# Transformer layer: windowed attention followed by routed and shared expert feed-forward

A Trainium2 kernel in raw Bass, and a series of changes to it. Each change is traced through the code, then its result is given.

The kernel handles tokens in groups of 256, four attention blocks of 64 queries to a group, with one instruction program per engine and orderings between engines written as semaphore counts. In the main sweep the tensor engine computes projections, scores, transposes and router logits into PSUM, while the scalar and vector engines copy them out and split fp32 values into high and low parts. The Pool engine computes reciprocal standard deviations, picks the slots of each token's chosen experts, and scatters normalised rows from the four-place buffer `z` to `z_slots` by indirect DMA, 64 counts of `s_sc` per group. A second phase runs the routed experts over tiles of gathered rows. The shared experts' sums are added into `xs` by `accumulate`, and `combined` adds the routed rows group by group.

## The inputs

The reference program's inputs, by name, type and shape:

~~~text
L0_attn_hidden: float32 [4, 1024, 256]
L0_attn_Wq: float32 [256, 256]
L0_attn_Wk: float32 [256, 256]
L0_attn_Wv: float32 [256, 256]
L0_attn_Wo: float32 [256, 256]
L0_ffn_gate_w: float32 [8, 256]
L0_ffn_lb_bias: float32 [8]
L0_ffn_expert_gate_w: float32 [8, 128, 256]
L0_ffn_expert_up_w: float32 [8, 128, 256]
L0_ffn_expert_down_w: float32 [8, 256, 128]
L0_ffn_shared_gate_w: float32 [256, 256]
L0_ffn_shared_up_w: float32 [256, 256]
L0_ffn_shared_down_w: float32 [256, 256]
~~~

## The kernel

This version passes the check below. Parts that the changes do not touch are left out, as marked.

~~~python
from contextlib import ExitStack
import concourse.bass as bass
from concourse import mybir
F32 = mybir.dt.float32
F32R = mybir.dt.float32r
I32 = mybir.dt.int32
BF16 = mybir.dt.bfloat16
ALU = mybir.AluOpType
ACT = mybir.ActivationFunctionType
AX = mybir.AxisListType
P = 128
D = 256
KT = D // P
H, HD = 16, 16
WIN = 64
GT = 256
TPG = GT // P
BPG = GT // WIN
HPT = P // HD
QH = HPT // 2
E = 8
EI = 128
MASKED = -1.0e30
EPS = 1e-5
K = 2
ZR = D + 2
def expert_tiles(T):
    return -(-((K * T + E * (P - 1)) // P) // 8) * 8
def constants(T):
    at, c = {}, 0
    for name, n in (("token", T // P), ("before", P), ("region", E), ("expert", E), ("lower", E * E),
                    ("upto", E * E), ("tile_rows", T // P), ("tile", expert_tiles(T)), ("choice", K), ("quad", HPT // 2), ("index", 1)):
        at[name] = (c, n)
        c += n
    return at, c
def layer(nc, x, wqkvo, wgate, bias, wffn, identity, consts, out):
    T = x.shape[0]
    NT = T // P
    NG = T // GT
    GPB = 1024 // GT
    XC = 8
    NS = wffn.shape[1] - E
    NTS = expert_tiles(T)
    REGION = T + P
    GA = 5
    NU = 3
    NW = E + NS
    at, NCONST = constants(T)
    with ExitStack() as ctx:
        def sb(name, shape, dt=F32):
            return ctx.enter_context(nc.sbuf_tensor(name, shape, dt))
        def sem(name):
            return ctx.enter_context(nc.semaphore(name))
        def f(ap):
            return ap.bitcast(F32)
        xs = sb("xs", [P, NT, D])
# ... lines 57 to 70 left out
        pvs = sb("pvs", [P, 2 * KT * WIN])
        rden = sb("rden", [P, HPT])
        o = sb("o", [P, P])
        qs = sb("qs", [P, KT * GT])
        oT = sb("oT", [P, 2, 2, BPG, WIN], F32R)
        z = sb("z", [P, GPB, TPG, ZR])
        zT = sb("zT", [P, 2, KT, GT], F32R)
        graw = sb("graw", [P, KT, E])
        wG = sb("wG", [P, 2, KT, 2, E], F32R)
        stats = sb("stats", [P, 2, TPG, 6])
        mv = sb("mv", [P, 2, TPG, 2])
        rstd = sb("rstd", [P, 2, TPG])
        mhalf, epsb = sb("mhalf", [P, TPG]), sb("epsb", [P, TPG])
        identf = sb("identf", [P, P])
        identb = sb("identb", [P, P], BF16)
        window_mask = sb("window_mask", [P, P], BF16)
        mask_first = sb("mask_first", [P, P], BF16)
        onesf = sb("onesf", [P, P])
        logits = sb("logits", [P, NT, E])
        biasb = sb("biasb", [P, E])
        wraw_of = sb("wraw_of", [P, 2, 6 * P])
        cst = sb("cst", [P, NCONST])
        before = sb("before", [P, P], BF16)
        onesb = sb("onesb", [P, P], BF16)
        cmp_gt, cmp_eq = sb("cmp_gt", [P, TPG, E, E]), sb("cmp_eq", [P, TPG, E, E])
# ... lines 96 to 113 left out
        ps = ctx.enter_context(nc.psum_tensor("ps", [P, 8, 512], F32))
        S = [ps[:, 2 * i:2 * i + 2, :] for i in range(2)]
# ... lines 116 to 124 left out
        NY = len(ya)
# ... lines 126 to 133 left out
        def const(name):
            return cst[:, at[name][0]:at[name][0] + at[name][1]]
        s_zt = [sem(f"zT_loaded_{i}") for i in range(5)]
        zt_places = [flat.rearrange("p (a k c) -> p a k c", a=2, k=KT) for flat in (
            wAflat[:, 2560:3584], yT[:, :, :, :].rearrange("p a k c -> p (a k c)"), wAflat[:, 1024:2048],
            oT[:, :, :, :, :].rearrange("p a k b c -> p (a k b c)"), zT[:, :, :, :].rearrange("p a k c -> p (a k c)"))]
        zt_order = [g % 2 for g in range(GA)] + [(g - GA) % 5 for g in range(GA, NG)]
        zt_of = [(zt_places[n], s_zt[n], 16 * (zt_order[:g].count(n) + 1)) for g, n in enumerate(zt_order)]
        PV, RT, BANK_A, BANK_B = 4, 5, 6, 7
        unit_banks = (0, 1, BANK_A)
        pv = ps[:, PV, 0:2 * KT * WIN].rearrange("p (r q) -> p r q", r=2 * KT)
        pvT = ps[:, PV, 2 * KT * WIN:2 * KT * WIN + KT * P].rearrange("p (h d) -> p h d", h=HPT)
        o_T = ps[:, PV, 0:P]
        s_x = [sem(f"x_loaded_{i}") for i in range(XC)]
        s_x0 = sem("first_x_loaded")
        s_w2 = sem("weights_vo_loaded")
        s_masks, s_bd2 = sem("masks_ready"), sem("first_q_by_other_heads")
        s_w = sem("weights_loaded")
        s_id, s_const = sem("identity_loaded"), sem("constants_loaded")
        s_wf = [sem(f"ffn_weights_loaded_{i}") for i in range(2)]
        s_pool = sem("pool_setup")
        s_setup = sem("constants_ready")
        s_v1 = sem("first_keys_zeroed")
        s_pad = sem("padding_zeroed")
        s_wA = sem("attention_weights_split")
        s_wAl = sem("attention_weights_lo")
        s_bn = [sem(f"bn_stats_{i}_ready") for i in range(2)]
        s_st = [sem(f"mean_var_{i}_ready") for i in range(2)]
        s_ve = [sem(f"var_eps_{i}_ready") for i in range(2)]
        s_rs = [sem(f"rstd_{i}_ready") for i in range(2)]
        s_yz = [sem("y_ready"), sem("z_ready")]
        s_yTp, s_yTh, s_yTl = sem("yT_in_psum"), sem("yT_hi"), sem("yT_lo")
        s_qp, s_qs, s_bd = sem("q_in_psum"), sem("q_copied"), sem("q_by_heads")
        s_kp, s_k = sem("k_in_psum"), sem("k_copied")
        s_vp, s_v = sem("v_in_psum"), sem("v_copied")
        s_halo = sem("key_halo_copied")
        s_S, s_R, s_RT = sem("scores_in_psum"), sem("block_maxima"), sem("maxima_transposed")
        s_nm, s_nh, s_nl = sem("neg_max"), sem("neg_max_hi"), sem("neg_max_lo")
        s_mr = [sem("mrow_loaded_0"), sem("mrow_loaded_1")]
        s_M, s_P = sem("scores_shifted"), sem("probs_ready")
        s_pv, s_pvc, s_pvT = sem("pv_in_psum"), sem("pv_copied"), sem("pv_by_queries")
        s_rc, s_o, s_oTp = sem("reciprocals"), sem("o_ready"), sem("oT_in_psum")
# ... lines 176 to 202 left out
        z_slots = nc.dram_tensor("z_slots", (E * REGION + P, ZR), F32, kind="Internal").ap()
        y_rows = nc.dram_tensor("y_rows", (K * T, D), F32, kind="Internal").ap()
        zT_dram = nc.dram_tensor("zT_scratch", (NG, P, 2 * KT * GT), F32, kind="Internal").ap()
        def wait_apart(eng, s, value):
            if not isinstance(value, int):
                value = eng.to_reg(value)
                eng.wait_ge(s_w, 16)
            eng.wait_ge(s, value)
        def after(eng, s, value):
            if not isinstance(value, int) or value > 0:
                eng.wait_ge(s, value)
        def weights_at(w):
            return (w + E) % NW
        def sweep(eng, step, prologue, epilogue):
# ... lines 217 to 219 left out
            epilogue()
        def sweep_tiles(eng, tile, begin=None):
            def eight(q, first, last):
                if begin:
                    begin(q)
# ... lines 225 to 228 left out
        def later(q, m, d):
            return 8 * q + m + d, q + (m + d) // 8, (m + d) % 8
        XPC = NT // XC
        with nc.Block() as block:
            @block.sync
            def _(eng):
# ... lines 235 to 243 left out
                def load_x(i):
                    eng.dma_start(xs[:, i * XPC:(i + 1) * XPC, :],
                                  xv[:, i * XPC:(i + 1) * XPC, :]).then_inc(s_x[i], 16)
# ... lines 247 to 250 left out
                def load_weights(w):
                    after(eng, s_wFl, 2 * (w - 1))
                    eng.dma_start(wraw_of[:, w % 2, :], wffn[:, weights_at(w), :]).then_inc(s_wf[w % 2], 16)
                load_weights(0)
                load_weights(1)
                eng.dma_start(wD[:, :, :], wffn[:, E:E + NS, 4 * P:6 * P]).then_inc(s_wD, 16)
                def load_mrow(b, pb):
                    for part, ready in enumerate((s_nh, s_nl)):
# ... lines 259 to 261 left out
                def store_zt(G):
# ... lines 263 to 265 left out
                    eng.dma_start(dst, f(zT[:, :, :, :]).rearrange("p a k c -> p (a k c)")).then_inc(s_zst, 16)
                def step(g, turn, place, par, old, ahead):
                    for n in range(BPG):
                        if ahead or n < BPG - 1:
                            load_mrow(BPG * g + n + 1, (n + 1) % 2)
                        if n == 1 and 4 <= g < NW + 2:
                            load_weights(g - 2)
                        if n == 1 and old >= 2:
                            store_zt(g - 2)
# ... lines 275 to 277 left out
                def epilogue():
                    eng.wait_ge(s_S, BPG * NG)
                    eng.wait_ge(s_zst, 32)
                    for g in range(2):
# ... lines 282 to 291 left out
                for e in range(E):
                    row = eng.snap(fill_regs[e], min_val=0, max_val=E * REGION - P)
                    eng.dma_start(z_slots[bass.ds(row, P), :], fill[:, :]).then_inc(s_fill, 16)
                eng.dma_start(z_slots[E * REGION:E * REGION + P, :], fill[:, :]).then_inc(s_fill, 16)
                eng.wait_ge(s_fill, 16 * (E + 1))
                for c in range(GPB):
                    eng.wait_ge(s_sc[c], 64 * NG // GPB)
                eng.wait_ge(s_tab, 1)
                row_regs = [eng.alloc_register(f"row_{m}") for m in range(8)]
                def rows_of(q):
                    eng.load(row_regs, tile_row[0:1, bass.ds(8 * q, 8)])
                def load_rows(q8, m8, first, last):
                    t, q, m = later(q8, m8, 0)
                    row = eng.snap(row_regs[m8], min_val=0, max_val=E * REGION)
                    after(eng, s_T, t - 7)
                    after(eng, s_ds, t - 7)
                    eng.dma_start(zin[:, m, :], z_slots[bass.ds(row, P), :]).then_inc(s_zin[m], 16)
                sweep_tiles(eng, load_rows, rows_of)
                yv = y_rows.rearrange("(t p j) d -> p t (j d)", p=P, j=K)
# ... lines 311 to 325 left out
            def _(eng):
                count = [0]
                def chain(ins):
                    count[0] += 1
                    ins.then_inc(s_pool, 1)
                    eng.wait_ge(s_pool, count[0])
                chain(eng.memset(mhalf[:, :], -0.5))
                chain(eng.memset(epsb[:, :], EPS))
                def rstd_of(which, value):
                    eng.wait_ge(s_st[which], TPG * value)
                    eng.tensor_tensor(rstd[:, which, :], mv[:, which, :, 1], epsb[:, :], ALU.add).then_inc(s_ve[which], 1)
                    eng.wait_ge(s_ve[which], value)
                    eng.tensor_tensor(rstd[:, which, :], rstd[:, which, :], mhalf[:, :], ALU.pow).then_inc(s_rs[which], 1)
                eng.memset(shift[:, :, :], 0.0).then_inc(s_pad, 1)
                eng.memset(rmax[:, :, :], 0.0).then_inc(s_pad, 1)
# ... lines 341 to 348 left out
                chain(eng.tensor_copy(mask_first[:, :], maskf[:, :]))
                rstd_of(0, 1)
                eng.wait_ge(s_id, 16)
                eng.tensor_copy(identb[:, :], identf[:, :]).then_inc(s_masks, 1)
                eng.memset(onesb[:, :], 1.0).then_inc(s_masks, 1)
                chain(eng.memset(onesf[:, :], 1.0))
                rstd_of(0, 2)
                eng.wait_ge(s_const, 48)
                chain(eng.tensor_copy(before[:, :], const("before")))
                chain(eng.memset(fill[:, 0:D], 0.0))
                chain(eng.memset(fill[:, D:D + 1], 1.0 * K * T))
                chain(eng.memset(fill[:, D + 1:D + 2], -1.0))
                eng.memset(seen[:, :], 0.0).then_inc(s_setup, 1)
                eng.wait_ge(s_setup, 1)
                def places(G, c):
                    eng.wait_ge(s_rk, 8 * (G + 1))
                    eng.tensor_tensor(picked[:, K, :, :], chosen[:, G % 2, 0, :, :],
                                      const("expert").unsqueeze(1).to_broadcast([P, TPG, E]), ALU.mult).then_inc(s_pl, 1)
                    eng.wait_ge(s_sl, G + 1)
                    eng.tensor_tensor(picked[:, 0:K, :, :], slots[:, :, :].unsqueeze(1).to_broadcast([P, K, TPG, E]),
                                      chosen[:, G % 2, :, :, :], ALU.mult).then_inc(s_pl, 1)
                    eng.tensor_tensor(seen[:, :], seen[:, :], sel[:, TPG * G, :], ALU.add).then_inc(s_pl, 1)
                    eng.wait_ge(s_pl, 8 * G + 3)
                    eng.tensor_tensor(seen[:, :], seen[:, :], sel[:, TPG * G + 1, :], ALU.add).then_inc(s_pl, 1)
                    for n, w in ((5, 4), (6, 2), (7, 1)):
                        eng.tensor_tensor(picked[:, :, :, 0:w], picked[:, :, :, 0:w], picked[:, :, :, w:2 * w],
                                          ALU.add).then_inc(s_pl, 1)
                        eng.wait_ge(s_pl, 8 * G + n)
                    eng.tensor_copy(slot[:, c, :, :], picked[:, 0:K, :, 0]).then_inc(s_ix, 1)
                    eng.tensor_copy(z[:, c, :, D + 1], picked[:, K, :, 0]).then_inc(s_pl, 1)
                def scatter(G, c):
                    eng.wait_ge(s_pl, 8 * (G + 1))
                    eng.wait_ge(s_ix, G + 1)
                    for t in range(TPG):
                        for j in range(K):
                            eng.indirect_dma_start(z_slots, bass.IndirectOffsetOnAxis(ap=slot[:, c, j, t:t + 1], axis=0),
                                                   z[:, c, t, :], None, bounds_check=E * REGION - 1,
                                                   oob_is_err=False).then_inc(s_sc[c], 16)
                def step(g, turn, place, par, old, ahead):
                    if g and g + 2 < NG:
                        rstd_of(0, g + 3)
                    if g >= GPB:
                        places(g - GPB, place)
                        scatter(g - GPB, place)
                    if not ahead:
                        places(g - 3, (place + 1) % GPB)
                    if old:
                        if g > GPB:
                            eng.wait_ge(s_sc[(g - 1) % GPB], 64 * ((g - 1) // GPB))
                        rstd_of(1, g)
                def prologue():
                    rstd_of(0, 3)
                def epilogue():
                    scatter(NG - 4, 0)
                    places(NG - 3, 1)
                    scatter(NG - 3, 1)
                    eng.wait_ge(s_sc[(NG - 1) % GPB], 64 * ((NG - 1) // GPB))
                    rstd_of(1, NG)
                    places(NG - 2, 2)
# ... lines 408 to 410 left out
                sweep(eng, step, prologue, epilogue)
                def rows_out(q8, m8, first, last):
                    t, q, m = later(q8, m8, 0)
                    wait_apart(eng, s_y1, t + 1)
# ... lines 415 to 424 left out
            def _(eng):
                def product(out, lhsT, rhs, start, stop, skip=False):
                    for n, (a, b) in enumerate(((0, 0), (0, 1), (1, 0))):
                        mm = eng.matmul(out, lhsT(a), rhs(b), start=start and n == 0,
                                        stop=stop and n == 2, skip_group_check=skip)
                    return mm
                def bank(n):
                    return ps[:, n, :].rearrange("p (a c) -> p a c", a=2)
# ... lines 433 to 438 left out
                def yT_of(G):
                    eng.wait_ge(s_yz[0], TPG * (G + 1))
                    transposes(y, BANK_A, s_yTp)
                def q_of(G, chunks=range(KT), ks=range(KT)):
# ... lines 443 to 448 left out
                    if KT - 1 in chunks:
                        mm.then_inc(s_qp, 1)
                def k_of(G, chunks=range(KT), ks=range(KT), to=BANK_A):
                    if 0 in chunks and 0 in ks and to == BANK_A:
                        eng.wait_ge(s_qs, G + 1)
# ... lines 454 to 469 left out
                def scores_of(b, par, n, mask):
# ... lines 471 to 475 left out
                    for m in range(KT):
                        for c in range(2):
                            mm = eng.matmul(S[n % 2][:, c, m * QH * WIN:(m + 1) * QH * WIN],
                                            kT[rows[c], par, m, n:n + 2, :].rearrange("p a c -> p (a c)"),
                                            bd[rows[c], par, m, n, :, :].rearrange("p h q -> p (h q)"),
                                            start=False, stop=m == KT - 1)
                    mm.then_inc(s_S, 1)
                def maxima_T(b, n):
                    eng.wait_ge(s_R, b + 1)
# ... lines 485 to 510 left out
                def oT_of(b):
                    eng.wait_ge(s_o, b + 1)
                    eng.transpose(o_T, o[:, :], identf[:, :]).then_inc(s_oTp, 1)
                def wo_of(G, tiles=range(TPG)):
                    if 0 in tiles:
                        eng.wait_ge(s_oTl, BPG * (G + 1))
                        after(eng, s_zTl, G)
                    for t in tiles:
                        for c in range(2):
                            mm = product(bank(BANK_B)[:, t, :], lambda a: oT[:, a, c, 2 * t:2 * t + 2, :].rearrange("p b q -> p (b q)"),
                                         lambda b: wA[:, b, 3, c, :], c == 0, c == 1)
                        mm.then_inc(s_wo, 1)
                def zT_of(G, c):
                    eng.wait_ge(s_x2, TPG * (G + 1))
                    eng.wait_ge(s_yz[1], TPG * (G + 1))
                    after(eng, s_lg, G)
                    transposes(z[:, c], BANK_B, s_zTp)
# ... lines 528 to 538 left out
                def places_of(G):
# ... lines 540 to 546 left out
                    eng.matmul(out[1], onesb[:, :], one[0], start=False, stop=False)
                    eng.matmul(out[1], onesb[:, :], seen[:, :], start=False, stop=True).then_inc(s_cum, 1)
                def step(g, turn, place, par, old, ahead):
                    for n in range(BPG):
# ... lines 551 to 579 left out
                        if project:
                            project(g + 1, (0,), (1,))
                        if n == 3 and ahead and old >= 2:
                            eng.wait_ge(s_x2, TPG * g)
                            logits_of(g - 2, (0,))
                        if old or n:
                            pvT_of(b - 1)
                        if n == 3 and ahead and old >= 2:
                            logits_of(g - 2, (1,))
                        if n == 3 and ahead == 2:
                            eng.wait_ge(s_v, g + 2)
                            yT_of(g + 2)
                        if project:
                            project(g + 1, (1,))
                        if n == 1 and not ahead:
                            eng.wait_ge(s_lg, g - 1)
                        if n in (1, 2) and old:
                            wo_of(g - 1, (n - 1,))
                        if n == 0 and old >= 2:
                            zT_of(g - 2, (place - 2) % GPB)
                        if old or n:
                            oT_of(b - 1)
                        if n == 3 and not ahead:
                            zT_of(g - 1, (place - 1) % GPB)
                def prologue():
                    eng.wait_ge(s_pad, 1)
                    for i in range(12):
                        eng.matmul(ps[:, 2, :], shift[:, 0, 0:P], shift[:, 1, :], start=True, stop=True)
                    eng.wait_ge(s_id, 16)
                    yT_of(0)
                    eng.wait_ge(s_wAl, 1)
                    q_of(0)
# ... lines 612 to 645 left out
                def epilogue():
# ... lines 647 to 666 left out
                    eng.wait_ge(s_rk, 8 * NG)
                    eng.wait_ge(s_ix, NG - 1)
                    for n, column in enumerate((sel[:, NT - 2, :], sel[:, NT - 1, :], seen[:, :])):
                        mm = eng.matmul(ps[:, RT, 288:288 + E], onesb[:, :], column, start=n == 0, stop=n == 2)
# ... lines 671 to 675 left out
                    eng.matmul(ps[:, BANK_B, 64:64 + 2 * NTS], onesf[:, :], probs[:, 0, 64:64 + 2 * NTS],
                               start=True, stop=True).then_inc(s_tb, 1)
                    down(3)
                    gate_up(6)
                    down(4)
                    gate_up(7)
                    eng.wait_ge(s_cs, 1)
                    eng.matmul(ps[:, BANK_B, 0:E], onesf[:, :], wsum, start=True, stop=True).then_inc(s_tot, 1)
                    down(5)
                    gate_up(8)
                    eng.wait_ge(s_dw, 1)
                    eng.matmul(ps[:, BANK_B, 256:256 + NTS], onesf[:, :], diag[2], start=True, stop=True).then_inc(s_wb, 1)
                    down(6)
                    gate_up(9)
# ... lines 690 to 693 left out
                def experts_of(q):
                    eng.load(expert_regs[8 * (q % 2):8 * (q % 2) + 8], tile_ei[0:1, bass.ds(8 * q, 8)])
                def weights(e, a, c0, c1):
                    return wF[a][:, bass.ds(e, 1), c0:c1].rearrange("p o c -> p (o c)")
# ... lines 698 to 717 left out
                def tile_down(t, q, m):
                    e = eng.snap(expert_regs[t % 16], min_val=0, max_val=E - 1)
                    eng.wait_ge(s_hTl, t + 1)
                    if t < 2:
                        eng.wait_ge(s_acc, GA - 1 + t)
                    after(eng, s_y1, t - 1)
                    product(ps[:, 2 + m % 2, 0:D], lambda a: hT[:, m % 2, a, :],
                            lambda b: weights(e, b, 4 * P, 6 * P), True, True).then_inc(s_d1, 1)
                def tile(q, m, first, last):
                    if not (last and m >= 6):
                        rows_T(*later(q, m, 2))
# ... lines 729 to 750 left out
            def _(eng):
                def flat(ap):
                    return ap.rearrange("p a k c -> p (a k c)")
                def hi_of(dst, src_bank, s_in, s_out, G):
# ... lines 755 to 767 left out
                def q_copy(G):
                    eng.wait_ge(s_qp, G + 1)
                    eng.copy(qs[:, :], ps[:, BANK_A, :]).then_inc(s_qs, 1)
                    eng.wait_ge(s_qs, G + 1)
                def q_by_heads(G, par, heads, last=QH - 1):
                    for h in heads:
                        spread = eng.activation(bd[:, par, :, :, h, :],
                                                qs[:, :].rearrange("p (m n q) -> p m n q", m=KT, n=BPG),
                                                ACT.Copy, scale=const("quad")[:, h:h + 1])
                        if h == last:
                            spread.then_inc(s_bd, 1)
                def k_copy(G, par, at=BANK_A):
                    eng.wait_ge(s_kp, G + 1)
                    eng.copy(kT[:, par, :, 1:BPG + 1, :].rearrange("p k b c -> p k (b c)"),
                             ps[:, at, :].rearrange("p (a c) -> p a c", a=2)).then_inc(s_k, 1)
                def exp_of(b, n, first):
                    eng.wait_ge(s_M, b + 1)
                    if not (first and n < 2):
# ... lines 786 to 794 left out
                def zT_hi(G, stored):
                    if stored:
                        eng.wait_ge(s_zst, 16 * G)
                    hi_of(zT[:, 0, :, :], BANK_B, s_zTp, s_zTh, G)
                def step(g, turn, place, par, old, ahead):
                    for n in range(BPG):
                        if old == 0 and n == 0:
                            eng.wait_ge(s_wAl, 4)
                        b = BPG * g + n
                        exp_of(b, n, old == 0)
                        if old or n:
                            pv_copy(b - 1)
                        if n == 0 and ahead:
                            q_copy(g + 1)
                        if n == 0 and old >= 2:
                            zT_hi(g - 2, old >= 3)
                        if n == 1 and ahead:
                            q_by_heads(g + 1, 1 - par, (1, 2))
                            k_copy(g + 1, 1 - par)
                        if n == 2 and ahead:
                            v_copy(g + 1, 1 - par, (0,))
                        if n == 3 and 2 <= g < NW + 2:
                            w = g - 2
                            eng.wait_ge(s_wf[w % 2], 16 * (w // 2 + 1))
                            eng.copy(wF[0][:, weights_at(w), :], wraw_of[:, w % 2, :]).then_inc(s_wFh, 1)
                        if n == 3 and ahead == 2:
                            hi_of(yT[:, 0, :, :], BANK_A, s_yTp, s_yTh, g + 2)
                        if old or n:
                            if n in (1, 3) and old:
                                eng.wait_ge(s_wo, TPG * (g - 1) + (n + 1) // 2)
                            oT_hi(b - 1, (n - 1) % BPG)
                        if n == 0 and ahead:
                            q_by_heads(g + 1, 1 - par, (0,))
                        if n == 1 and ahead:
                            q_by_heads(g + 1, 1 - par, (3,))
                            eng.wait_ge(s_k, g + 1)
                            eng.copy(kT[:, 1 - par, :, 0, :], kT[:, par, :, BPG, :]).then_inc(s_halo, 1)
                        if n == 2 and ahead:
                            v_copy(g + 1, 1 - par, (1, 2, 3))
# ... lines 834 to 895 left out
                def scaled(t, q, m):
# ... lines 897 to 899 left out
                    eng.activation(yo[:, m, :], ps[:, 2 + m % 2, 0:D], ACT.Copy, scale=w).then_inc(s_y1, 1)
                def tile(q, m, first, last):
                    if not (last and m >= 6):
                        rows_hi(*later(q, m, 2))
# ... lines 904 to 908 left out
                silu(0, 0, 0)
                eng.wait_ge(s_tw, 1)
                sweep_tiles(eng, tile)
                scaled(NTS - 1, NTS // 8 - 1, 7)
                for i in range(NS * GA, NS * NG):
                    silu_of(i)
            @block.vector
            def _(eng):
                def lo_of(dst, hi, src_bank, s_in, s_out, G):
                    eng.wait_ge(s_in, G + 1)
                    eng.tensor_tensor(dst, ps[:, src_bank, :].rearrange("p (a c) -> p a c", a=2), f(hi),
                                      ALU.subtract).then_inc(s_out, 1)
                def statistics(which, G):
                    for t in range(TPG):
                        eng.bn_stats(stats[:, which, t, :], xs[:, bass.ds(TPG * G + t, 1), :].rearrange("p o d -> p (o d)")
                                     ).then_inc(s_bn[which], 1)
                    for t in range(TPG):
                        wait_apart(eng, s_bn[which], TPG * G + t + 1)
                        eng.bn_aggr(mv[:, which, t, :], stats[:, which, t, :]).then_inc(s_st[which], 1)
                def normalise(which, G, c=0):
                    eng.wait_ge(s_rs[which], G + 1)
                    for t in range(TPG):
                        eng.tensor_scalar((y, z[:, c])[which][:, t, 0:D],
                                          xs[:, bass.ds(TPG * G + t, 1), :].rearrange("p o d -> p (o d)"),
                                          mv[:, which, t, 0:1], rstd[:, which, t:t + 1], ALU.subtract, ALU.mult
                                          ).then_inc(s_yz[which], 1)
                    if which == 1:
                        eng.tensor_copy(z[:, c, :, D], cst[:, bass.ds(TPG * G, TPG)]).then_inc(s_tok, 1)
                def maxima(b, n):
                    eng.wait_ge(s_S, b + 1)
                    eng.tensor_reduce(rmax[:, n % 2, 0:32], S[n % 2].rearrange("p a (c q) -> p (a c) q", q=32), AX.X,
                                      ALU.max, apply_transpose=True).then_inc(s_R, 1)
                def neg_max(b, n):
                    eng.wait_ge(s_RT, b + 1)
                    eng.tensor_reduce(negm[:, n % 2, :], ps[0:32, RT, 0:P].rearrange("p (g q) -> p q g", g=4), AX.X,
                                      ALU.max, negate=True).then_inc(s_nm, 1)
                    eng.wait_ge(s_nm, b + 1)
                    eng.tensor_copy(negs[0:32, n % 2, :], negm[:, n % 2, :]).then_inc(s_nh, 1)
# ... lines 947 to 965 left out
                def split_weights(w, half):
                    eng.wait_ge(s_wFh, w + 1)
                    c = slice(3 * P * half, 3 * P * (half + 1))
                    eng.tensor_tensor(wF[1][:, weights_at(w), c], wraw_of[:, w % 2, c], f(wF[0][:, weights_at(w), c]),
                                      ALU.subtract).then_inc(s_wFl, 1)
                def logits_add(G):
                    eng.wait_ge(s_lgp, G + 1)
                    eng.tensor_reduce(logits[:, bass.ds(TPG * G, TPG), :],
                                      ps[:, BANK_B, 0:32].rearrange("p (t a e) -> p t e a", t=2, a=2), AX.X,
                                      ALU.add).then_inc(s_lg, 1)
                def link(ins, value):
                    ins.then_inc(s_rk, 1)
                    eng.wait_ge(s_rk, value)
                def comparisons(G):
                    lg = logits[:, bass.ds(TPG * G, TPG), :]
                    other = lg.unsqueeze(2).to_broadcast([P, TPG, E, E])
                    own = lg.unsqueeze(3).to_broadcast([P, TPG, E, E])
                    lower = const("lower").rearrange("p (e f) -> p e f", e=E).unsqueeze(1).to_broadcast([P, TPG, E, E])
                    eng.wait_ge(s_lg, G + 1)
                    link(eng.tensor_tensor(lg, lg, biasb[:, :].unsqueeze(1).to_broadcast([P, TPG, E]), ALU.add), 8 * G + 1)
                    eng.tensor_tensor(cmp_gt[:, :, :, :], other, own, ALU.is_gt).then_inc(s_rk, 1)
                    link(eng.tensor_tensor(cmp_eq[:, :, :, :], other, own, ALU.is_equal), 8 * G + 3)
                    link(eng.tensor_tensor(cmp_eq[:, :, :, :], cmp_eq[:, :, :, :], lower, ALU.mult), 8 * G + 4)
                def ranks(G):
                    link(eng.tensor_tensor(cmp_gt[:, :, :, :], cmp_gt[:, :, :, :], cmp_eq[:, :, :, :], ALU.add), 8 * G + 5)
                    link(eng.tensor_reduce(rank[:, :, :], cmp_gt[:, :, :, :], AX.X, ALU.add), 8 * G + 6)
# ... lines 992 to 997 left out
                def places_copy(G):
                    eng.wait_ge(s_cum, G + 1)
                    after(eng, s_ix, G)
                    eng.tensor_tensor(slots[:, :, :], ps[:, RT, 256:256 + TPG * E].rearrange("p (t e) -> p t e", e=E),
                                      const("region").unsqueeze(1).to_broadcast([P, TPG, E]), ALU.add).then_inc(s_sl, 1)
                def step(g, turn, place, par, old, ahead):
                    for n in range(BPG):
                        b = BPG * g + n
                        n2 = (n + 1) % BPG
                        if n == 0 and old == 3 and g > 3:
                            places_copy(g - 4)
                        if ahead or n < BPG - 1:
                            maxima(b + 1, n2)
                        if n == 0 and old >= 2:
                            normalise(1, g - 2, (place - 2) % GPB)
                        if ahead or n < BPG - 1:
                            neg_max(b + 1, n2)
                        if n == 1 and not ahead:
                            logits_add(g - 2)
                        if n == 2 and not ahead:
                            places_copy(g - 3)
                        if old or n:
                            o_of(b - 1)
                        if n == 0 and ahead == 2:
                            normalise(0, g + 2)
                        if n == 0 and old >= 2:
                            lo_of(zT[:, 1, :, :], zT[:, 0, :, :], BANK_B, s_zTh, s_zTl, g - 2)
                        if n == 1 and old == 3:
                            comparisons(g - 3)
                            ranks(g - 3)
                        if n == 2 and 3 <= g < NW + 3:
                            split_weights(g - 3, 0)
                        if n == 2 and not ahead:
                            comparisons(g - 2)
                            ranks(g - 2)
                        if n == 2 and old:
                            residual(g - 1)
                        if n == 3 and g + 3 < NG:
                            for c in range(2, XC) if old == 1 else ():
                                eng.wait_ge(s_x[c], 16)
                            statistics(0, g + 3)
                        if n == 3 and ahead == 2:
                            lo_of(yT[:, 1, :, :], yT[:, 0, :, :], BANK_A, s_yTh, s_yTl, g + 2)
                        if n == 3 and not ahead:
                            places_copy(g - 2)
                            normalise(1, g - 1, (place - 1) % GPB)
                        if old or n:
                            oT_lo(b - 1, (n - 1) % BPG)
                        if n == 2 and old:
                            statistics(1, g - 1)
                        if n == 3 and ahead and old >= 2:
                            logits_add(g - 2)
                        if n == 3 and 3 <= g < NW + 3:
                            split_weights(g - 3, 1)
                def prologue():
# ... lines 1053 to 1071 left out
                    for h in range(2, QH):
                        eng.tensor_scalar(bd[:, 0, :, :, h, :], qs[:, :].rearrange("p (m n q) -> p m n q", m=KT, n=BPG),
                                          const("quad")[:, h:h + 1], None, ALU.mult).then_inc(s_bd2, 1)
                    normalise(0, 1)
                    eng.wait_ge(s_pad, 2)
# ... lines 1077 to 1087 left out
                def hidden_of(i):
                    eng.wait_ge(s_sg, i + 1)
                    after(eng, s_yd, i - 2)
                    u = i % NU
                    eng.tensor_tensor(hf[:, u, :], sg[:, u, :], ps[:, unit_banks[u], GT:2 * GT], ALU.mult).then_inc(s_hf, 1)
                def accumulate(g):
                    eng.wait_ge(s_yd, NS * (g + 1))
                    xg = xs[:, TPG * g:TPG * (g + 1), :].rearrange("p t d -> p (t d)")
                    eng.tensor_tensor(xg, xg, ps[:, 2 + (g + GA) % 2, :], ALU.add).then_inc(s_acc, 1)
                count = [0]
                def chain(ins):
                    count[0] += 1
                    ins.then_inc(s_rt, 1)
                    eng.wait_ge(s_rt, count[0])
# ... lines 1102 to 1113 left out
                def tile_table():
# ... lines 1115 to 1120 left out
                    eng.tensor_scalar(diag[0], identf[:, 0:NTS], e_col, None, ALU.mult)
                    eng.tensor_scalar(diag[1], identf[:, 0:NTS], row_col, None, ALU.mult).then_inc(s_dg, 1)
                def tile_places():
                    chain(eng.memset(tile_ei[:, :], 0))
# ... lines 1125 to 1143 left out
                def weight_column():
                    chain(eng.tensor_scalar(fit, const("expert"), e_col, None, ALU.is_equal))
                    chain(eng.tensor_tensor(fit, fit, mean_w, ALU.mult))
                    chain(eng.tensor_reduce(w_col, fit, AX.X, ALU.add))
                    eng.tensor_scalar(diag[2], identf[:, 0:NTS], w_col, None, ALU.mult).then_inc(s_dw, 1)
                def tile_weights():
                    eng.wait_ge(s_wb, 1)
                    eng.tensor_copy(tile_w[:, :], ps[:, BANK_B, 256:256 + NTS]).then_inc(s_tw, 1)
                def epilogue():
                    def zT_lo(G):
                        lo_of(zT[:, 1, :, :], zT[:, 0, :, :], BANK_B, s_zTh, s_zTl, G)
# ... lines 1155 to 1204 left out
                def destinations(t, q, m):
                    eng.wait_ge(s_zin[m], 16 * (q + 1))
                    after(eng, s_ysc[m], 16 * q)
                    eng.tensor_scalar(dest[:, m:m + 1], zin[:, m, D + 1:D + 2], tile_e[:, t:t + 1], zin[:, m, D:D + 1],
                                      ALU.not_equal, ALU.add).then_inc(s_ds, 1)
                def tile(q, m, first, last):
                    if not (last and m >= 6):
                        rows_lo(*later(q, m, 2))
                    if not (last and m == 7):
                        hidden(*later(q, m, 1))
                    hidden_lo(*later(q, m, 0))
                    destinations(*later(q, m, 0))
                rows_lo(0, 0, 0)
                rows_lo(1, 0, 1)
                accumulate(GA - 1)
                hidden(0, 0, 0)
                sweep_tiles(eng, tile)
                def combined(g):
                    eng.wait_ge(s_yy, g + 1)
                    eng.wait_ge(s_acc, max(g, GA - 1) + 1)
                    eng.tensor_tensor(xs[:, TPG * g:TPG * (g + 1), :], xs[:, TPG * g:TPG * (g + 1), :],
                                      ya[g % NY][:, 0, :, :], ALU.add).then_inc(s_cb, 1)
                turn_of = [max(5 * g // 4 + 3, 2 * (g - GA) + 3) for g in range(NG)]
                for n in range(NS * (NG - GA)):
                    hidden_of(NS * GA + n)
                    if n % 2 and n > 1:
                        accumulate(GA + (n - 3) // 2)
                    for g in range(NG):
                        if turn_of[g] == n:
                            combined(g)
                accumulate(NG - 1)
                for g in range(NG):
                    if turn_of[g] >= NS * (NG - GA):
                        combined(g)
def kernel(**inputs):
    import numpy as np
    import concourse.bacc as bacc
    from concourse import mybir as my
    from concourse.bass_utils import run_bass_kernel_spmd
    def transposed(w):
        return w.T.reshape(KT, P, w.shape[0]).transpose(1, 0, 2)
    a = {k: np.asarray(v) for k, v in inputs.items()}
    x = a["L0_attn_hidden"]
    heads = np.arange(H).reshape(2, KT, QH).transpose(1, 0, 2).reshape(-1)
    by_heads = (HD * heads[:, None] + np.arange(HD)).reshape(-1)
    wqkvo = np.stack([transposed(a["L0_attn_Wq"][by_heads]), transposed(a["L0_attn_Wk"][by_heads]),
                      transposed(a["L0_attn_Wv"]), transposed(a["L0_attn_Wo"])], 1)
    def expert(gate, up, down):
        return np.concatenate([np.stack([transposed(gate), transposed(up)], 2).reshape(P, -1), down.T], 1)
    ffn = [expert(a["L0_ffn_expert_gate_w"][e], a["L0_ffn_expert_up_w"][e], a["L0_ffn_expert_down_w"][e])
           for e in range(E)]
    for i in range(0, a["L0_ffn_shared_gate_w"].shape[0], EI):
        ffn.append(expert(a["L0_ffn_shared_gate_w"][i:i + EI], a["L0_ffn_shared_up_w"][i:i + EI],
                          a["L0_ffn_shared_down_w"][:, i:i + EI]))
    T = x.shape[0] * x.shape[1]
    e, p = np.arange(E), np.arange(P)
    values = {
        "token": K * (p[:, None] + P * np.arange(T // P)),
        "before": p[:, None] < p,
        "region": e * (T + P),
        "expert": e,
        "lower": (e[:, None] > e).reshape(-1),
        "upto": (e[:, None] >= e).reshape(-1),
        "tile_rows": P * np.arange(T // P),
        "tile": np.arange(expert_tiles(T)),
        "choice": np.arange(K),
        "quad": p[:, None] // HD % QH == np.arange(QH),
        "index": p[:, None],
    }
    at, n = constants(T)
    consts = np.zeros((P, n), np.float32)
    for name, (c, w) in at.items():
        consts[:, c:c + w] = values[name]
    arrays = {
        "x": x.reshape(-1, D),
        "wqkvo": wqkvo.reshape(P, -1),
        "wgate": transposed(a["L0_ffn_gate_w"]),
        "bias": a["L0_ffn_lb_bias"],
        "wffn": np.stack(ffn, 1),
        "identity": np.eye(P, dtype=np.float32),
        "consts": consts,
    }
    arrays = {k: np.ascontiguousarray(v) for k, v in arrays.items()}
    nc = bacc.Bacc("TRN2", target_bir_lowering=False, num_devices=1)
    args = [nc.dram_tensor(k, v.shape, my.dt.from_np(v.dtype), kind="ExternalInput").ap() for k, v in arrays.items()]
    args.append(nc.dram_tensor("out", arrays["x"].shape, my.dt.float32, kind="ExternalOutput").ap())
    layer(nc, *args)
    r = run_bass_kernel_spmd(nc, [arrays], core_ids=[0])
    return r.results[0]["out"].reshape(x.shape)
~~~

## The check

Each version is built for the chip and then run in the instruction-level simulator with its race detector on. The run must end, and the outputs must be finite and agree with the reference within bounds. A version can fail by a data race (a PSUM bank conflict among them), a semaphore race, a deadlock, NaN or inf, wrong values, a read of memory that it has not written, or a refusal by the build. The simulator fills memory that was never written with NaN and refuses most reads of bytes that still belong to an earlier tile.

## Change 1, to the kernel above

~~~diff
--- before.py
+++ after.py
@@ -376,20 +376,24 @@
                         eng.wait_ge(s_pl, 8 * G + n)
                     eng.tensor_copy(slot[:, c, :, :], picked[:, 0:K, :, 0]).then_inc(s_ix, 1)
                     eng.tensor_copy(z[:, c, :, D + 1], picked[:, K, :, 0]).then_inc(s_pl, 1)
-                def scatter(G, c):
-                    eng.wait_ge(s_pl, 8 * (G + 1))
-                    eng.wait_ge(s_ix, G + 1)
-                    for t in range(TPG):
-                        for j in range(K):
-                            eng.indirect_dma_start(z_slots, bass.IndirectOffsetOnAxis(ap=slot[:, c, j, t:t + 1], axis=0),
-                                                   z[:, c, t, :], None, bounds_check=E * REGION - 1,
-                                                   oob_is_err=False).then_inc(s_sc[c], 16)
+                def scatter(G, c, pairs=range(TPG * K)):
+                    if 0 in pairs:
+                        eng.wait_ge(s_pl, 8 * (G + 1))
+                        eng.wait_ge(s_ix, G + 1)
+                    for n in pairs:
+                        t, j = n // K, n % K
+                        eng.indirect_dma_start(z_slots, bass.IndirectOffsetOnAxis(ap=slot[:, c, j, t:t + 1], axis=0),
+                                               z[:, c, t, :], None, bounds_check=E * REGION - 1,
+                                               oob_is_err=False).then_inc(s_sc[c], 16)
                 def step(g, turn, place, par, old, ahead):
                     if g and g + 2 < NG:
                         rstd_of(0, g + 3)
                     if g >= GPB:
                         places(g - GPB, place)
-                        scatter(g - GPB, place)
+                        for n in range(TPG * K):
+                            if n in (1, 2) and ahead:
+                                eng.wait_ge(s_S, BPG * g + n + 3)
+                            scatter(g - GPB, place, (n,))
                     if not ahead:
                         places(g - 3, (place + 1) % GPB)
                     if old:
~~~

The Pool's `scatter` now takes a list of token-and-choice pairs, and `step` issues the four pairs one at a time, with waits on `s_S` before the second and third while `ahead` holds. Two things are to be checked: whether each awaited `s_S` count is reachable without Pool work queued behind the wait, and whether every group's four indirect DMAs still follow the `s_pl` and `s_ix` waits.

`scores_of` ends in `mm.then_inc(s_S, 1)`, one count per block. The waits ask for 4g + 4 and 4g + 5, the last score of group g and the first of group g + 1, which exists while `ahead` holds. Behind them on the Pool queue stand three pairs, `rstd_of(1, g)` and step g + 1. `rstd_of(1, g)` feeds `normalise(1, g - 1)`, and the next `rstd_of(0, g + 4)` feeds `normalise(0, g + 3)`. Both run in vector step g + 1, behind a `maxima` that already needs `s_S` at 4g + 6. The next `places(g - 3, ...)` raises `s_ix` for `places_copy(g - 2)`, in vector step g + 2, or, when step g + 1 is the last, at its `n == 2`, behind the same `maxima`. `rstd_of(0, g + 3)` and `places(g - GPB, place)` stand ahead of the waits. Neither count needs work held behind it.

Pair 0 satisfies `if 0 in pairs` and waits for `s_pl` and `s_ix`; pairs 1 to 3 follow on the same queue, and `n // K, n % K` keeps the order. Four DMAs still give 64 on `s_sc[c]`, awaited before `rstd_of` lets `z[:, c]` be rewritten. The epilogue's default covers all four pairs.

Verdict: it passes the check.

Result: the version passed the check.

## Change 2, on top of change 1

This one passes the check and is taken as given; a later change starts from it.

~~~diff
--- before.py
+++ after.py
@@ -23,7 +23,7 @@
 MASKED = -1.0e30
 EPS = 1e-5
 K = 2
-ZR = D + 2
+ZR = D + 16
 def expert_tiles(T):
     return -(-((K * T + E * (P - 1)) // P) // 8) * 8
 def constants(T):
@@ -144,6 +144,11 @@
         pv = ps[:, PV, 0:2 * KT * WIN].rearrange("p (r q) -> p r q", r=2 * KT)
         pvT = ps[:, PV, 2 * KT * WIN:2 * KT * WIN + KT * P].rearrange("p (h d) -> p h d", h=HPT)
         o_T = ps[:, PV, 0:P]
+        LAST = BPG * NG - 1
+        pvs_of_last = qs[:, 0:2 * KT * WIN]
+        wo_banks = (BANK_A, 2)
+        def pv_bank(b):
+            return 1 if isinstance(b, int) and b == LAST else PV
         s_x = [sem(f"x_loaded_{i}") for i in range(XC)]
         s_x0 = sem("first_x_loaded")
         s_w2 = sem("weights_vo_loaded")
@@ -358,6 +363,8 @@
                 chain(eng.memset(fill[:, 0:D], 0.0))
                 chain(eng.memset(fill[:, D:D + 1], 1.0 * K * T))
                 chain(eng.memset(fill[:, D + 1:D + 2], -1.0))
+                chain(eng.memset(fill[:, D + 2:ZR], 0.0))
+                chain(eng.memset(z[:, :, :, D + 2:ZR].rearrange("p g t c -> p (g t) c"), 0.0))
                 eng.memset(seen[:, :], 0.0).then_inc(s_setup, 1)
                 eng.wait_ge(s_setup, 1)
                 def places(G, c):
@@ -390,10 +397,7 @@
                         rstd_of(0, g + 3)
                     if g >= GPB:
                         places(g - GPB, place)
-                        for n in range(TPG * K):
-                            if n in (1, 2) and ahead:
-                                eng.wait_ge(s_S, BPG * g + n + 3)
-                            scatter(g - GPB, place, (n,))
+                        scatter(g - GPB, place)
                     if not ahead:
                         places(g - 3, (place + 1) % GPB)
                     if old:
~~~

## Change 3, to the kernel above

~~~diff
--- before.py
+++ after.py
@@ -1224,17 +1224,16 @@
                     eng.wait_ge(s_acc, max(g, GA - 1) + 1)
                     eng.tensor_tensor(xs[:, TPG * g:TPG * (g + 1), :], xs[:, TPG * g:TPG * (g + 1), :],
                                       ya[g % NY][:, 0, :, :], ALU.add).then_inc(s_cb, 1)
-                turn_of = [max(5 * g // 4 + 3, 2 * (g - GA) + 3) for g in range(NG)]
+                turns = {5 * g // 4 + 3: g for g in range(NG)}
                 for n in range(NS * (NG - GA)):
                     hidden_of(NS * GA + n)
                     if n % 2 and n > 1:
                         accumulate(GA + (n - 3) // 2)
-                    for g in range(NG):
-                        if turn_of[g] == n:
-                            combined(g)
+                    if n in turns:
+                        combined(turns[n])
                 accumulate(NG - 1)
                 for g in range(NG):
-                    if turn_of[g] >= NS * (NG - GA):
+                    if 5 * g // 4 + 3 >= NS * (NG - GA):
                         combined(g)
 def kernel(**inputs):
     import numpy as np
~~~

The turn at which the vector queue runs `combined(g)` becomes `5 * g // 4 + 3` alone, looked up in a dictionary, without the lower bound `2 * (g - GA) + 3`. Two things are to be checked: whether `accumulate(g)` precedes `combined(g)` on that queue for every `g` whose `s_acc` count it supplies, and whether the loop and the tail together run `combined` exactly once per group.

`accumulate(g)` raises `s_acc` once per group. In the loop it runs at odd n from 3, so group g of 5 or more falls at n = 2(g - 5) + 3, two turns per group with NS = 2. `split_weights` reaches step 12 for its NW = 10 weight sets, and `XPC = NT // XC` makes NG a multiple of 4, so NG is at least 16 and the loop has at least 22 turns.

Group 13 has turn 65 // 4 + 3 = 19, where `accumulate(13)` comes just before it. Group 14 has turn 70 // 4 + 3 = 20, but `accumulate(14)` comes at n = 21. At n = 20 groups 0 to 13 have given `s_acc` = 14, while `combined(14)` waits for 15. The Trainium skill's PSUM page calls the VectorE queue strict FIFO, so `accumulate(14)`, like every later `accumulate`, stays behind a wait that needs one more count.

The keys `5 * g // 4 + 3` strictly increase, so none is lost, and the tail takes those past the loop: one call per group. That place holds, but the queue never gets past group 14.

Verdict: it deadlocks.

Result: the version deadlocked.

~~~text
DeadlockException: Deadlock detected!
simulate(): machine quiescent with 14 timeline(s) still parked — deadlock:
  Core 0: DVE waits for an instruction of its own.
  Core 0: DVE is stuck at I-14555 (TensorTensor, kernel.py:1225): rows_accumulated (Sem244) is 14 and must be >= 15. DVE I-14560 (TensorTensor, kernel.py:1096) would add 1, but comes 3 instructions after this wait, on the same engine; 1 more instruction would add to it.
  Core 0: ACT is stuck at I-14572 (EventSemaphore, just after kernel.py:859): barrier_Pool_Activation_PE_DVE_SP_release (Sem97) is 0 and must be >= 1. PL I-14581 (EventSemaphore) would add 4, but comes 1 instruction after I-14580, where PL is stuck.
[cut]
~~~

## Change 4, on top of change 2

~~~diff
--- before.py
+++ after.py
@@ -23,7 +23,7 @@
 MASKED = -1.0e30
 EPS = 1e-5
 K = 2
-ZR = D + 16
+ZR = D + 2
 def expert_tiles(T):
     return -(-((K * T + E * (P - 1)) // P) // 8) * 8
 def constants(T):
@@ -363,8 +363,6 @@
                 chain(eng.memset(fill[:, 0:D], 0.0))
                 chain(eng.memset(fill[:, D:D + 1], 1.0 * K * T))
                 chain(eng.memset(fill[:, D + 1:D + 2], -1.0))
-                chain(eng.memset(fill[:, D + 2:ZR], 0.0))
-                chain(eng.memset(z[:, :, :, D + 2:ZR].rearrange("p g t c -> p (g t) c"), 0.0))
                 eng.memset(seen[:, :], 0.0).then_inc(s_setup, 1)
                 eng.wait_ge(s_setup, 1)
                 def places(G, c):
@@ -397,9 +395,11 @@
                         rstd_of(0, g + 3)
                     if g >= GPB:
                         places(g - GPB, place)
-                        scatter(g - GPB, place)
+                        scatter(g - GPB, place, (0, 1))
                     if not ahead:
+                        scatter(g - GPB, place, (2, 3))
                         places(g - 3, (place + 1) % GPB)
+                        scatter(g - 3, (place + 1) % GPB, (0, 1))
                     if old:
                         if g > GPB:
                             eng.wait_ge(s_sc[(g - 1) % GPB], 64 * ((g - 1) // GPB))
~~~

`ZR` returns to `D + 2` without the padding memsets, and `step` now scatters pairs 0 and 1 of a group, with pairs 2 and 3 and half of group `g - 3` under `not ahead`. Two things are to be checked: whether pairs 2 and 3 are issued in every step, so `s_sc` reaches its awaited counts, and whether `step` and `epilogue` together scatter group `NG - 4` exactly once.

`scatter(g - GPB, place, (2, 3))` stands under `if not ahead:`, which `places(g - 3, ...)` beside the epilogue's `scatter(NG - 4, 0)` marks as the final step, g = NG - 1. In every earlier step only pairs 0 and 1 go out. Step 4 scatters group 0 in place 0, and `s_sc[0]` gets 2 × 16 = 32.

In step 5, `g > GPB` first holds, and the Pool reaches `eng.wait_ge(s_sc[(g - 1) % GPB], 64 * ((g - 1) // GPB))`, which asks `s_sc[0]` for 64. The next increment of `s_sc[0]` belongs to group 4's scatter in step 8, behind this wait on the same Pool queue. So `rstd_of(1, 5)` is never issued and `s_rs[1]` stays at 4. The vector queue stops in step 6 at `normalise(1, 4)`, which needs 5. `zT_of(4)` then lacks its `s_yz[1]` count, and `zT_hi(4)` its `s_zTp` count.

Group NG - 4 holds a second fault: the final step sends its pairs 0 and 1, and the epilogue sends all four again. Step 5 comes first, and there the kernel deadlocks.

Verdict: it deadlocks.

Result: the version deadlocked.

~~~text
DeadlockException: Deadlock detected!
simulate(): machine quiescent with 20 timeline(s) still parked — deadlock:
  core 0 I-10369: parked on SemWait { wait: SyncWait { sync_type: semaphore, id: 169, ant_name: Some("zT_in_psum"), wait_mode: sem_ge_imm, wait_value: Some(5), wait_reg: None }, receive_overhead_ns: 8 }
  core 0 I-10371: parked on DeviceAcquire { device: Engine { engine: Activation, component: WAIT_STAGE }, role: OTHER, parts: DeviceParts { mask: 65535, mode: 0 } }
  core 0 I-10372: parked on DeviceAcquire { device: Engine { engine: Activation, component: WAIT_STAGE }, role: OTHER, parts: DeviceParts { mask: 65535, mode: 0 } }
  core 0 I-10374: parked on DeviceAcquire { device: Engine { engine: Activation, component: WAIT_STAGE }, role: OTHER, parts: DeviceParts { mask: 65535, mode: 0 } }
[cut]
~~~
